# Start-up path of the RWKV and MoE kernel: batch-0 mixes shared among Scalar, Vector and Pool, key-weight low parts moved to Pool, and the second max scan and lead moved ahead of the slot loop

A Trainium2 kernel in raw Bass, reviewed for correctness before it was run.

## The reference

~~~python
import numpy as np
import jax
import jax.numpy as jnp
def _softmax(x, axis=-1):
    return jax.nn.softmax(x, axis=axis)
def _gelu(x):
    return jax.nn.gelu(x, approximate=True)
def _silu(x):
    return jax.nn.silu(x)
def _sigmoid(x):
    return jax.nn.sigmoid(x)
def _layernorm(x, axis=-1, eps=1e-05):
    m = jnp.mean(x, axis=axis, keepdims=True)
    v = jnp.var(x, axis=axis, keepdims=True)
    return (x - m) / jnp.sqrt(v + eps)
def _scatter_add(tgt, idx, src, axis=0):
    return tgt.at[idx].add(src)
def _segment_sum(src, seg, n):
    return jax.ops.segment_sum(src, seg, n)
kernel_name = 'mk_seq_postln_d1_jaxref_r4_98ecc4'
def setup_inputs(seed: int=0):
    np.random.seed(seed)
    _w = jnp.asarray
    def _L0_attn_setup():
        import jax, jax.numpy as jnp
        import numpy as np
        B, T, H = (4, 512, 512)
        def _wkv(time_decay, time_first, k, v):
            td = -jnp.exp(time_decay.astype(jnp.float32))
            tf = time_first.astype(jnp.float32)
            kT = jnp.swapaxes(k, 0, 1).astype(jnp.float32)
            vT = jnp.swapaxes(v, 0, 1).astype(jnp.float32)
            bd = (k.shape[0], k.shape[2])
            init = (jnp.zeros(bd, jnp.float32), jnp.zeros(bd, jnp.float32), jnp.full(bd, -1e+38, jnp.float32))
            def step(carry, kv_t):
                num, den, mx = carry
                kt, vt = kv_t
                mfo = jnp.maximum(mx, kt + tf)
                e1 = jnp.exp(mx - mfo)
                e2 = jnp.exp(kt + tf - mfo)
                out = (e1 * num + e2 * vt) / (e1 * den + e2)
                mfs = jnp.maximum(mx + td, kt)
                e1s = jnp.exp(mx + td - mfs)
                e2s = jnp.exp(kt - mfs)
                return ((e1s * num + e2s * vt, e1s * den + e2s, mfs), out)
            _, outT = jax.lax.scan(step, init, (kT, vT))
            return jnp.swapaxes(outT, 0, 1).astype(k.dtype)
        key = jax.random.key(seed)
        ks = jax.random.split(key, 10)
        s = 0.02
        return {'hidden': jax.random.normal(ks[0], (B, T, H), jnp.float32), 'time_decay': jax.random.normal(ks[1], (H,), jnp.float32), 'time_first': jax.random.normal(ks[2], (H,), jnp.float32), 'time_mix_key': jax.random.uniform(ks[3], (1, 1, H), jnp.float32), 'time_mix_value': jax.random.uniform(ks[4], (1, 1, H), jnp.float32), 'time_mix_receptance': jax.random.uniform(ks[5], (1, 1, H), jnp.float32), 'Wk': jax.random.normal(ks[6], (H, H), jnp.float32) * s, 'Wv': jax.random.normal(ks[7], (H, H), jnp.float32) * s, 'Wr': jax.random.normal(ks[8], (H, H), jnp.float32) * s, 'Wo': jax.random.normal(ks[9], (H, H), jnp.float32) * s}
    _L0_attn_in = _L0_attn_setup()
    def _L0_ffn_setup():
        import jax, jax.numpy as jnp
        import numpy as np
        H = 512
        E = 8
        K = 2
        I = 16
        key = jax.random.key(seed)
        k1, k2, k3, k4 = jax.random.split(key, 4)
        B, T = (2, 1024)
        x = jax.random.normal(k1, (B, T, H), dtype=jnp.float32)
        router_w = jax.random.normal(k2, (E, H), dtype=jnp.float32) / np.sqrt(H)
        down_w = jax.random.normal(k3, (E, I, H), dtype=jnp.float32) / np.sqrt(H)
        up_w = jax.random.normal(k4, (E, H, I), dtype=jnp.float32) / np.sqrt(I)
        return {'x': x, 'router_w': router_w, 'down_w': down_w, 'up_w': up_w}
    _L0_ffn_in = _L0_ffn_setup()
    _d = {'L0_attn_hidden': _L0_attn_in['hidden'], 'L0_attn_time_decay': _L0_attn_in['time_decay'], 'L0_attn_time_first': _L0_attn_in['time_first'], 'L0_attn_time_mix_key': _L0_attn_in['time_mix_key'], 'L0_attn_time_mix_value': _L0_attn_in['time_mix_value'], 'L0_attn_time_mix_receptance': _L0_attn_in['time_mix_receptance'], 'L0_attn_Wk': _L0_attn_in['Wk'], 'L0_attn_Wv': _L0_attn_in['Wv'], 'L0_attn_Wr': _L0_attn_in['Wr'], 'L0_attn_Wo': _L0_attn_in['Wo'], 'L0_ffn_router_w': _L0_ffn_in['router_w'], 'L0_ffn_down_w': _L0_ffn_in['down_w'], 'L0_ffn_up_w': _L0_ffn_in['up_w']}
    _x0 = _d['L0_attn_hidden']
    _d['L0_attn_hidden'] = jax.random.normal(jax.random.fold_in(jax.random.key(seed), 1), (8, 512, 512), dtype=_x0.dtype)
    del _x0
    return _d
def reference(L0_attn_hidden, L0_attn_time_decay, L0_attn_time_first, L0_attn_time_mix_key, L0_attn_time_mix_value, L0_attn_time_mix_receptance, L0_attn_Wk, L0_attn_Wv, L0_attn_Wr, L0_attn_Wo, L0_ffn_router_w, L0_ffn_down_w, L0_ffn_up_w):
    def _L0_attn_ref(hidden, time_decay, time_first, time_mix_key, time_mix_value, time_mix_receptance, Wk, Wv, Wr, Wo):
        import jax, jax.numpy as jnp
        import numpy as np
        B, T, H = (4, 512, 512)
        def _wkv(time_decay, time_first, k, v):
            td = -jnp.exp(time_decay.astype(jnp.float32))
            tf = time_first.astype(jnp.float32)
            kT = jnp.swapaxes(k, 0, 1).astype(jnp.float32)
            vT = jnp.swapaxes(v, 0, 1).astype(jnp.float32)
            bd = (k.shape[0], k.shape[2])
            init = (jnp.zeros(bd, jnp.float32), jnp.zeros(bd, jnp.float32), jnp.full(bd, -1e+38, jnp.float32))
            def step(carry, kv_t):
                num, den, mx = carry
                kt, vt = kv_t
                mfo = jnp.maximum(mx, kt + tf)
                e1 = jnp.exp(mx - mfo)
                e2 = jnp.exp(kt + tf - mfo)
                out = (e1 * num + e2 * vt) / (e1 * den + e2)
                mfs = jnp.maximum(mx + td, kt)
                e1s = jnp.exp(mx + td - mfs)
                e2s = jnp.exp(kt - mfs)
                return ((e1s * num + e2s * vt, e1s * den + e2s, mfs), out)
            _, outT = jax.lax.scan(step, init, (kT, vT))
            return jnp.swapaxes(outT, 0, 1).astype(k.dtype)
        shifted = jnp.pad(hidden, ((0, 0), (1, 0), (0, 0)))[:, :-1]
        key = hidden * time_mix_key + shifted * (1.0 - time_mix_key)
        value = hidden * time_mix_value + shifted * (1.0 - time_mix_value)
        rec = hidden * time_mix_receptance + shifted * (1.0 - time_mix_receptance)
        k = key @ Wk
        v = value @ Wv
        r = jax.nn.sigmoid(rec @ Wr)
        rwkv = _wkv(time_decay, time_first, k, v)
        return r * rwkv @ Wo
    def _L0_ffn_ref(x, router_w, down_w, up_w):
        import jax, jax.numpy as jnp
        import numpy as np
        H = 512
        E = 8
        K = 2
        I = 16
        logits = jnp.einsum('bth,eh->bte', x, router_w)
        weights = jax.nn.softmax(logits, axis=-1)
        top_w, top_idx = jax.lax.top_k(weights, K)
        topk_mask = jnp.sum(jax.nn.one_hot(top_idx, E, dtype=x.dtype), axis=-2)
        gate = weights * topk_mask
        h = jnp.einsum('bth,eih->beti', x, down_w)
        a = jax.nn.silu(h)
        expert_out = jnp.einsum('beti,ehi->beth', a, up_w)
        out = jnp.einsum('beth,bte->bth', expert_out, gate)
        return out
    x = L0_attn_hidden
    x = _layernorm(x + _L0_attn_ref(x, L0_attn_time_decay, L0_attn_time_first, L0_attn_time_mix_key, L0_attn_time_mix_value, L0_attn_time_mix_receptance, L0_attn_Wk, L0_attn_Wv, L0_attn_Wr, L0_attn_Wo), axis=-1)
    x = _layernorm(x + _L0_ffn_ref(x, L0_ffn_router_w, L0_ffn_down_w, L0_ffn_up_w), axis=-1)
    return x
_drawn_inputs = setup_inputs
def setup_inputs(seed=0):
    import zlib
    import numpy as np
    out = dict(_drawn_inputs(seed))
    spreads = {}
    factors = {'L0_attn_time_mix_key': 4.851,
     'L0_attn_time_mix_receptance': 5.471,
     'L0_attn_Wk': 3.529,
     'L0_attn_Wr': 3.493,
     'L0_attn_time_first': 3.13}
    for name, (base, spread) in spreads.items():
        noise = np.random.default_rng([zlib.crc32(name.encode()), seed]).standard_normal(out[name].shape)
        drawn = base * np.exp(spread * noise) if base else spread * noise
        out[name] = jnp.asarray(drawn.astype(out[name].dtype))
    for name, factor in factors.items():
        out[name] = (out[name] * factor).astype(out[name].dtype)
    return out
~~~

## The kernel before

This version passed the check below.

Parts that the change does not touch are left out, as marked.

~~~python
import math
from contextlib import ExitStack
import concourse.bass as bass
from concourse import mybir
F32 = mybir.dt.float32
F32R = mybir.dt.float32r
ALU = mybir.AluOpType
ACT = mybir.ActivationFunctionType
AX = mybir.AxisListType
NB, T, H = 8, 512, 512
C = H // 128
NT = T // 128
E, I = 8, 16
EI = E * I
HD = EI + E
U = NB * C
LAST = NB - 1
NEG = -1e38
EPS = 1e-5
NKT = 4
NRW = 7
CLIP = 22.0
E_CLIP = math.exp(-CLIP)
TABLES = "natural_log_exp_and_others"
def rwkv_moe_postln(nc, x, xt, vec, wk, wv, wr, wo, dr, up, tri, out):
    with ExitStack() as ctx:
        def sb(name, shape, dt=F32):
            return ctx.enter_context(nc.sbuf_tensor(name, shape, dt))
        def bank(name):
            return ctx.enter_context(nc.psum_tensor(name, [128, 512], F32))
        def sem(name):
            return ctx.enter_context(nc.semaphore(name))
        WKH, WKL = sb("WKH", [128, C, H], F32R), sb("WKL", [128, C, H], F32R)
        WVH, WVL = sb("WVH", [128, C, H], F32R), sb("WVL", [128, C, H], F32R)
        WRH, WRL = sb("WRH", [128, C, H], F32R), sb("WRL", [128, C, H], F32R)
        WOH, WOL = sb("WOH", [128, C, H], F32R), sb("WOL", [128, C, H], F32R)
        DR = sb("DR", [128, C, HD])
        IDN = sb("IDN", [128, 128])
        TRI = sb("TRI", [128, E * E])
        VEC = sb("VEC", [128, 5, C])
        CST = sb("CST", [128, 4, C])
        XT = sb("XT", [128, C, T + 1])
        XN = [sb(f"XN{i}", [128, NT, H]) for i in range(2)]
        D = sb("D", [128, C, T])
        KT = sb("KT", [128, NKT, T])
        KH, KL = sb("KH", [128, C, T], F32R), sb("KL", [128, C, T], F32R)
        VH, VL = sb("VH", [128, C, T], F32R), sb("VL", [128, C, T], F32R)
        RH, RL = sb("RH", [128, C, T], F32R), sb("RL", [128, C, T], F32R)
        M = sb("M", [128, T + 1])
        EX = sb("EX", [128, 2, T])
        NUM, DEN = sb("NUM", [128, T + 1]), sb("DEN", [128, T + 1])
        NU, DQ = sb("NU", [128, T]), sb("DQ", [128, T])
        JUNK = sb("JUNK", [128, T])
        RW = sb("RW", [128, NRW, T])
        TH, TL = sb("TH", [128, C, 128], F32R), sb("TL", [128, C, 128], F32R)
        HS = [sb(f"HS{i}", [128, NT, HD]) for i in range(2)]
        GS = sb("GS", [128, 3, NT * E])
        GM = sb("GM", [128, 3, NT])
        SUM1, SQ1, LV1, RS1, NM1 = (sb(n + "1", [128, 3 * NT]) for n in ("SUM", "SQ", "LV", "RS", "NM"))
        ST, MV = sb("ST", [128, 7, 6]), sb("MV", [128, 7, 2])
        SQ2, LV2, RS2 = (sb(n + "2", [128, 3 * NT]) for n in ("SQ", "LV", "RS"))
        SUMU, NMU, ZERO = sb("SUMU", [128, 1]), sb("NMU", [128, 1]), sb("ZERO", [128, 1])
        with ExitStack() as shared:
            X1T, AGT, UP = (shared.enter_context(nc.sbuf_tensor(n, d, F32)) for n, d in
                            (("X1T", [128, C, T]), ("AGT", [128, T]), ("UP", [128, H])))
        AGL, AGH, _ = sb("AGL", [128, T], F32R), sb("AGH", [128, T], F32R), sb("X1U", [128, 2, T])
        UPH, UPL = sb("UPH", [128, H], F32R), sb("UPL", [128, H], F32R)
        PK = [bank("PK0"), bank("PK1")]
        PV, PR = bank("PV"), bank("PR")
        PP, PH, PT, PU = bank("PP"), bank("PH"), bank("PT"), bank("PU")
        UPT = KT[:, 1, :]
        TD, NTD, CC, QB = (CST[:, i, :] for i in range(4))
        def full(b, which, c):
            if b == 0:
                flat = [h[:, :, :].rearrange("p n h -> p (n h)")[:, 0:T] for h in (DR, *HS)]
                return ((RW[:, 2, :], flat[0], JUNK[:, :], KT[:, 3, :]), [RW[:, 3 + i, :] for i in range(C)],
                        (AGT[:, :], UP[:, :], flat[1], flat[2]))[which][c]
            if which == 2:
                return D[:, c, :]
            return KT[:, (C * (2 * (b - 1) + which) + c) % NKT, :]
# ... lines 81 to 87 left out
        STEPS = [(b, 0, NT) for b in range(LAST)] + [(LAST, 0, NT // 2), (LAST, NT // 2, NT)]
# ... lines 89 to 111 left out
        PARTS = [Part(k) for k in range(len(STEPS))]
# ... lines 113 to 135 left out
        MEASURED = [NT * (LAST - 2) + 1, NT * LAST + 2, NT * LAST + 3]
        MEASURED1 = [NT * LAST + 1, NT * LAST + 3]
        FINISHED = [NT * LAST + 2, NT * LAST + 3]
# ... lines 139 to 145 left out
        FIRST, SPLIT = NT, NT * LAST
        ODD = 3 * C
        def by_pool(n):
            return n - (n >= ODD)
        def rw_at(u):
            b, c = divmod(u, C)
            return 2 * (C - 1) - c if b % 2 else c
        def half_at(b, c):
            return C - 1 - c if b % 2 else c
        def halved(t):
            return min(t, SPLIT) - FIRST
        def sems(names):
            return {n: sem("s_" + n) for n in names.split()}
        q = sems("vec ws00 ws01 ws02 ws10 ws11 ws12 ws20 ws21 ws22 wo dr up tri out0 out1 out2 out3 xt0 xt1 xt2 xt3 xn0 xn1 xn2 xn3 xm0 xm1 xm2 xm3 "
                 "rh rl7 woh wol wol1 th tl cm idn etd td cc hw lwk lwv lwr z0 d0 "
                 "d kt hi lo k v r kc vc rc m w rl eb ea eq den p num bb c e rr t g ln f rw "
                 "wo_ res st1 mv1 sq1 lv1 rs1 nm1 nrp tr x1t h hc gx gm gd gr gs gw gt ge gq ga gk gg "
                 "sa se sl sg sh agd agt agc up_ res2 st2 mv2 sq2 lv2 rs2 nrm2 fin fina upx upm upc uph upl upt utc agl rl1")
        block = ctx.enter_context(nc.Block())
        SLOTS = range(U)
        def tiles_of(s):
# ... lines 167 to 174 left out
            if s == U - 1:
                return LAST - 1
            return s // C - 2 if s % C == 1 and batch(s // C - 2) else None
        @block.sync
        def _(eng):
            def load_xt(b, c):
                if b:
                    eng.wait_ge(q["kt"], 3 * C * (b - 1) + 2 * C + c + 1)
                eng.dma_start(XT[:, c, 1:T + 1], xt[b, 128 * c:128 * c + 128, :]).then_inc(q[f"xt{c}"], 16)
            def load_xn(b, n):
                if b == LAST:
                    eng.wait_ge(q["kt"], 3 * C * NB)
                    eng.dma_start(XT[:, n, 1:T + 1], x[b, 128 * n:128 * n + 128, :]).then_inc(q[f"xt{n}"], 16)
                    return
                if b >= 2:
                    eng.wait_ge(q[f"out{n}"], 16 * (b - 1))
                eng.dma_start(XN[b % 2][:, n, :], x[b, 128 * n:128 * n + 128, :])\
                   .then_inc(q[f"x{'nm'[b % 2]}{n}"], 16)
            def store(b, n):
                if NT * b + n == FINISHED[0]:
                    eng.wait_ge(q["fin"], 1)
                else:
                    eng.wait_ge(q["nrm2"], normalised(NT * b + n))
                eng.dma_start(out[b, 128 * n:128 * n + 128, :], xn_at(NT * b + n)).then_inc(q[f"out{n}"], 16)
            def load_w(dst, src, s, lo=0, hi=H):
                eng.dma_start(dst[:, :, lo:hi], src.rearrange("(c p) n -> p c n", p=128)[:, :, lo:hi])\
                   .then_inc(q[s], 16)
            eng.dma_start(VEC[:, :, :], vec).then_inc(q["vec"], 16)
            load_xt(0, 0)
            load_xt(0, 1)
            load_w(X1T, wk, "ws00", 0, 128)
            load_xt(0, 2)
            load_xt(0, 3)
            for i, (lo, hi) in enumerate(((0, 128), (128, 256), (256, H))):
                if i:
                    load_w(X1T, wk, f"ws0{i}", lo, hi)
                load_w(XN[0], wv, f"ws1{i}", lo, hi)
                load_w(XN[1], wr, f"ws2{i}", lo, hi)
            for c in range(C):
                load_xt(1, c)
            eng.dma_start(TRI[:, :], tri).then_inc(q["tri"], 16)
            eng.wait_ge(q["lwk"], 2)
            eng.wait_ge(q["k"], C)
            load_w(X1T, wo, "wo")
            load_w(DR, dr, "dr", 0, HD)
            eng.wait_ge(q["lwv"], C)
            eng.wait_ge(q["v"], C)
            for n in range(NT):
                load_xn(0, n)
            for c in range(C):
                load_xt(2, c)
            eng.wait_ge(q["lwr"], C)
            eng.wait_ge(q["r"], C)
            for n in range(NT):
                load_xn(1, n)
            eng.dma_start(UP[:, :], up).then_inc(q["up"], 16)
            for b in range(1, LAST):
                if b == LAST - 1:
                    eng.wait_ge(q["lo"], by_pool(3 * C * (LAST - 1) + C + 2))
                    eng.dma_start(UPT, up).then_inc(q["upt"], 16)
                if b >= 2:
# ... lines 236 to 250 left out
            for n in range(NT):
                eng.wait_ge(q[f"out{n}"], 16 * NB)
        @block.tensor
        def _(eng):
            def whole(dst, stage, u, which):
                o = slice(128 * u, 128 * u + 128)
                eng.wait_ge(q[f"ws{which}{min(u, 2)}"], 16)
                for c in range(C):
                    if u == 0:
                        eng.wait_ge(q["kt"], C * which + c + 1)
                    last = eng.matmul(dst[:, :], stage[:, c, o], full(0, which, c), start=(c == 0), stop=(c == C - 1))
                return last
            def split(dst, weights, high, low, u, which, freed):
                b, j = divmod(u, C)
                o = slice(128 * j, 128 * j + 128)
                wh, wl = weights
                first = j == 0
                if b == 1:
                    eng.wait_ge(q["hw"], which + 1)
                    eng.wait_ge(q[("lwk", "lwv", "lwr")[which]], j + 1 if which else 2)
                for c in range(C):
                    if first:
                        eng.wait_ge(q["hi"], C * (3 * (b - 1) + which) + c + 1)
                    eng.matmul(dst[:, :], wh[:, c, o], high[:, c, :], start=(c == 0), stop=False)
                    eng.matmul(dst[:, :], wl[:, c, o], high[:, c, :], start=False, stop=False)
                    if first and C * (3 * (b - 1) + which) + c + 1 == ODD:
                        eng.wait_ge(q["rl1"], 1)
                    elif first:
                        eng.wait_ge(q["lo"], by_pool(C * (3 * (b - 1) + which) + c + 1))
                    last = eng.matmul(dst[:, :], wh[:, c, o], low[:, c, :], start=False, stop=(c == C - 1))
                    if j == C - 1 and c < C - 1:
# ... lines 282 to 292 left out
            def rec(u):
                eng.wait_ge(q["rw"], u)
                last = split(PR, (WRH, WRL), RH, RL, u, 2, "rc") if u >= C else whole(PR, XN[1], u, 2)
                last.then_inc(q["r"], 1)
            def by_high(t, chunks, high):
                for c in chunks:
                    eng.matmul(projected_at(t), high(c), WOH[:, c, :], start=(c == 0), stop=False)
                    eng.matmul(projected_at(t), high(c), WOL[:, c, :], start=False, stop=False)
            def by_low(t, chunks, low):
                for c in chunks:
                    last = eng.matmul(projected_at(t), low(c), WOH[:, c, :], start=False, stop=(c == C - 1))
                return last
            def project(t):
# ... lines 306 to 320 left out
                if t == FIRST:
                    eng.wait_ge(q["wol"], 1)
                    eng.wait_ge(q["wol1"], 1)
                eng.wait_ge(q["th"], halved(t + 1))
                by_high(t, range(C), lambda c: TH[:, half_at(b, c), :])
                eng.wait_ge(q["tl"], halved(t + 1))
                by_low(t, range(C), lambda c: TL[:, half_at(b, c), :]).then_inc(q["wo_"], 1)
            def tokens(t):
                return slice(128 * (t % NT), 128 * (t % NT) + 128)
            def project_high(t):
# ... lines 331 to 337 left out
                else:
                    eng.wait_ge(q["hc"], NT * LAST)
                eng.wait_ge(q["rh"], C - 1)
                by_high(t, range(C - 1), lambda c: KH[:, c, tokens(t)])
            def project_low(t):
                eng.wait_ge(q["rl7"], C - 1)
                by_low(t, range(C - 1), lambda c: KL[:, c, tokens(t)])
            def project_rest(t):
                eng.wait_ge(q["rh"], C)
                by_high(t, range(C - 1, C), lambda c: KH[:, c, tokens(t)])
                eng.wait_ge(q["rl7"], C)
                by_low(t, range(C - 1, C), lambda c: KL[:, c, tokens(t)]).then_inc(q["wo_"], 1)
            def turn(t):
                b, n = divmod(t, NT)
                if t == 0:
                    eng.wait_ge(q["idn"], 1)
                elif b < LAST:
                    eng.wait_ge(q["x1t"], t)
# ... lines 356 to 383 left out
            def ffn_turn(k):
                p = PARTS[k]
                eng.wait_ge(q["agd"], k + 1)
                if k > LAST:
                    eng.wait_ge(q["res"], NT * NB)
                elif k == LAST:
                    eng.wait_ge(q["res2"], NT * (LAST - 2) + 3)
# ... lines 391 to 400 left out
            def ffn_up(t):
# ... lines 402 to 427 left out
                    last = eng.matmul(up_at(t), AGL[:, o:o + 128], UPH[:, :], start=False, stop=True)
                else:
                    eng.wait_ge(q["utc"], 1)
                    last = eng.matmul(up_at(t), PARTS[k].agt[:, o:o + 128], UPT, start=True, stop=True)
                last.then_inc(q["up_"], 1)
            eng.wait_ge(q["z0"], 1)
            for _ in range(4):
                eng.matmul(PP[:, :], RW[:, 0, 0:128], RW[:, 0, :], start=True, stop=True)
            key(0)
            key(1)
            value(0)
            for s in SLOTS:
                b, j = divmod(s, C)
                t2, t3 = NT * (b - 2), NT * (b - 3)
# ... lines 442 to 508 left out
            ffn_turn(LAST + 1)
            ffn_up(t6 + 3)
            for t in range(t7, NT * NB):
                ffn_up(t)
        @block.scalar
        def _(eng):
            eng.preload_act_table_set(TABLES)
            def act(s, *a, **k):
                eng.activation(*a, **k).then_inc(q[s], 1)
            def decay_gates(u):
                j, w, ex = u % C, PK[u % 2], EX
                eng.wait_ge(q["w"], u + 1)
                if u:
# ... lines 522 to 524 left out
                if u == 0:
                    eng.wait_ge(q["cc"], 2)
                act("rl", ex[:, 0, :], w[:, :], ACT.Relu, scale=-1.0)
                act("rl", ex[:, 1, :], w[:, :], ACT.Relu, bias=QB[:, j:j + 1], scale=-1.0)
# ... lines 529 to 544 left out
            def factor(u):
                eng.wait_ge(q["ln"], u + 1)
                act("f", PR[:, :], PR[:, :], ACT.Exp, scale=-1.0)
            def highs(b, which, chunks=range(C)):
                high, done, freed = ((KH, "k", "kc"), (VH, "v", "vc"), (RH, "r", "rc"))[which]
                for c in chunks:
                    eng.wait_ge(q["kt"], C * (3 * b + which) + c + 1)
                    if b > 1 and c < C - 1:
                        eng.wait_ge(q[freed], (C - 1) * (b - 2) + c + 1)
                    elif b > 1:
                        eng.wait_ge(q[done], C * b)
                    act("hi", high[:, c, :], full(b, which, c), ACT.Copy)
            def spread(t):
                if t in MEASURED1:
# ... lines 559 to 569 left out
            def spread2(t, n=1):
# ... lines 571 to 575 left out
                else:
# ... lines 577 to 579 left out
                    eng.wait_ge(q["sq2"], squared(t + n - 1, MEASURED))
                    eng.activation(LV2[:, cols], SQ2[:, cols], ACT.Ln, bias=EPS, scale=1.0 / H).then_inc(q["lv2"], n)
                eng.wait_ge(q["lv2"], t + n)
                eng.activation(RS2[:, cols], LV2[:, cols], ACT.Exp, scale=-0.5).then_inc(q["rs2"], n)
            def square2(t, junk):
                eng.wait_ge(q["res2"], t + 1)
                act("sq2", junk, xn_at(t), ACT.Square, accum_out=SQ2[:, col(t)])
            def root2(t, n):
                cols = slice(col(t).start, col(t).start + n)
                eng.wait_ge(q["sq2"], squared(t + n - 1, MEASURED))
                eng.activation(LV2[:, cols], SQ2[:, cols], ACT.Ln, bias=EPS, scale=1.0 / H).then_inc(q["lv2"], n)
                eng.wait_ge(q["lv2"], t + n)
                eng.activation(RS2[:, cols], LV2[:, cols], ACT.Exp, scale=-0.5).then_inc(q["rs2"], n)
            def turned(t):
                eng.wait_ge(q["tr"], t + 1)
                if t == NT * LAST:
                    eng.wait_ge(q["lo"], by_pool(3 * C * LAST))
                elif t == FIRST:
                    eng.wait_ge(q["wol"], 1)
                    eng.wait_ge(q["wol1"], 1)
                elif t and t < FIRST:
                    eng.wait_ge(q["h"], t)
# ... lines 602 to 618 left out
            def ffn_in(k):
# ... lines 620 to 624 left out
                elif k == LAST - 1:
                    eng.wait_ge(q["lo"], by_pool(3 * C * LAST))
                act("sa", p.tiled(p.s1), p.hs[:, :, 0:EI], ACT.Relu, bias=CLIP)
                eng.wait_ge(q["gd"], k + 1)
# ... lines 629 to 635 left out
            def ffn_out(k):
# ... lines 637 to 642 left out
                act("agc", p.agt, p.turned_at, ACT.Copy)
            eng.wait_ge(q["vec"], 16)
            act("etd", NTD, VEC[:, 0, :], ACT.Exp)
            def high_weights(i):
                stage, high = ((X1T, WKH), (XN[0], WVH), (XN[1], WRH))[i]
                for n in range(3):
                    eng.wait_ge(q[f"ws{i}{n}"], 16)
                act("hw", high[:, :, :], stage[:, :, :], ACT.Copy)
            decay_gates(0)
            decay_exps(0)
            high_weights(0)
            high_weights(1)
            for s in SLOTS:
                b, j = divmod(s, C)
                t2, t3 = NT * (b - 2), NT * (b - 3)
# ... lines 658 to 766 left out
            spread2(t7 + 3)
            eng.wait_ge(q["rs2"], NT * NB)
            act("fina", xn_at(t7 + 3), xn_at(t7 + 3), ACT.Copy, scale=RS2[:, col(t7 + 3)])
            eng.wait_ge(q["fina"], 1)
            eng.dma_start(out[LAST, 128 * 3:128 * 4, :], xn_at(t7 + 3)).then_inc(q["out3"], 16)
        @block.vector
        def _(eng):
            def scan_max(u):
                j = u % C
                eng.wait_ge(q["k"], u + 1)
                eng.wait_ge(q["w"], u)
                eng.tensor_tensor_scan(M[:, 1:T + 1], TD[:, j:j + 1].to_broadcast([128, T]), PK[u % 2][:, :], NEG,
                                       ALU.add, ALU.max).then_inc(q["m"], 1)
            def lead(u):
                j, pk = u % C, PK[u % 2]
                eng.wait_ge(q["m"], u + 1)
                eng.scalar_tensor_tensor(out=pk[:, :], in0=pk[:, :], scalar=NTD[:, j:j + 1],
                                         in1=M[:, 0:T], op0=ALU.add, op1=ALU.subtract).then_inc(q["w"], 1)
            def scan_den(u):
                eng.wait_ge(q["eb"], u + 1)
# ... lines 787 to 790 left out
            def value_kept(u):
                b = EX[:, 0, :]
                eng.wait_ge(q["v"], u + 1)
                eng.wait_ge(q["den"], u + 1)
                eng.tensor_tensor(b, b, PV[:, :], ALU.mult).then_inc(q["p"], 1)
            def value_now(u):
                eng.wait_ge(q["eq"], u + 1)
                eng.wait_ge(q["p"], u + 1)
                eng.tensor_tensor(PV[:, :], EX[:, 1, :], PV[:, :], ALU.mult).then_inc(q["bb"], 1)
            def scan_num(u):
                eng.wait_ge(q["p"], u + 1)
# ... lines 802 to 804 left out
            def numerator(u):
                eng.wait_ge(q["num"], u + 1)
                eng.wait_ge(q["bb"], u + 1)
                eng.wait_ge(q["rw"], u)
                eng.tensor_tensor(NU[:, :], NUM[:, 0:T], PV[:, :], ALU.add).then_inc(q["c"], 1)
            def gate(u):
                eng.wait_ge(q["e"], u + 1)
                eng.wait_ge(q["t"], u + 1)
                eng.scalar_tensor_tensor(out=PR[:, :], in0=PR[:, :], scalar=E_CLIP, in1=DQ[:, :],
                                         op0=ALU.add, op1=ALU.mult).then_inc(q["g"], 1)
            def weigh(u):
                eng.wait_ge(q["f"], u + 1)
                eng.wait_ge(q["c"], u + 1)
                if u >= NRW:
                    over = NT * ((u - NRW) // C + 1)
                    if FIRST < over <= SPLIT:
                        eng.wait_ge(q["tl"], halved(over))
                    else:
                        eng.wait_ge(q["wo_"], over)
                eng.tensor_tensor(RW[:, rw_at(u), :], NU[:, :], PR[:, :], ALU.mult).then_inc(q["rw"], 1)
            def mix(b, which, c):
                if b:
                    eng.wait_ge(q["d"], C // 2 + C * (b - 1) + c + 1)
                else:
                    eng.wait_ge(q["d0" if c % 2 else "d"], c // 2 + 1)
                if b and which < 2:
                    i = C * (2 * (b - 1) + which) + c
                    if i >= NKT:
                        eng.wait_ge(q["lo"], by_pool(C * (3 * ((i - NKT) // (2 * C))) + (i - NKT) % (2 * C) + 1))
                if b == 1 and which == 0 and c == 3:
                    eng.wait_ge(q["k"], C)
                eng.scalar_tensor_tensor(out=full(b, which, c), in0=D[:, c, :], scalar=VEC[:, 2 + which, c:c + 1],
                                         in1=XT[:, c, 0:T], op0=ALU.mult, op1=ALU.add).then_inc(q["kt"], 1)
            def mixes(b, which, *chunks):
                if batch(b):
                    for c in chunks:
                        mix(b, which, c)
            def residual(t):
                b, n = divmod(t, NT)
                if b == LAST:
                    eng.wait_ge(q[f"xt{n}"], 16 * (NB + 1))
                else:
                    eng.wait_ge(q[f"x{'nm'[b % 2]}{n}"], 16 * (b // 2 + 1))
                eng.wait_ge(q["wo_"], t + 1)
                eng.scalar_tensor_tensor(out=xn_at(t), in0=projected_at(t), scalar=1.0, in1=xn_at(t), op0=ALU.mult,
                                         op1=ALU.add, accum_out=SUM1[:, col(t)]).then_inc(q["res"], 1)
            def residual2(t):
                eng.wait_ge(q["up_"], t + 1)
                eng.tensor_tensor(xn_at(t), up_at(t), xn_at(t), ALU.add).then_inc(q["res2"], 1)
            def moments(t):
                i = MEASURED1.index(t)
# ... lines 856 to 859 left out
            def finish(t):
                eng.wait_ge(q["rs2"], t + 1)
                eng.tensor_scalar(xn_at(t), xn_at(t), RS2[:, col(t)], None, ALU.mult).then_inc(q["fin"], 1)
            def moments2(t):
                i = MEASURED.index(t)
# ... lines 865 to 877 left out
            def gate_top(k):
# ... lines 879 to 889 left out
                elif k == LAST - 1:
                    eng.wait_ge(q["lo"], by_pool(3 * C * LAST))
                eng.tensor_tensor(eq, pick(2), pick(3), ALU.is_equal).then_inc(q["ge"], 1)
                eng.tensor_tensor(gt, pick(2), pick(3), ALU.is_gt).then_inc(q["gt"], 1)
                eng.wait_ge(q["ge"], k + 1)
                eng.tensor_tensor(eq, eq, tri, ALU.mult).then_inc(q["gq"], 1)
                eng.wait_ge(q["gx"], k + 1)
                eng.tensor_reduce(p.gm[1], p.tiled(p.gs[0]), AX.X, ALU.add).then_inc(q["gs"], 1)
                eng.wait_ge(q["gq"], k + 1)
                eng.wait_ge(q["gt"], k + 1)
                eng.tensor_tensor(p.gt, p.gt, p.eq, ALU.add).then_inc(q["ga"], 1)
                eng.wait_ge(q["gs"], k + 1)
                eng.reciprocal(p.gm[2], p.gm[1]).then_inc(q["gr"], 1)
                eng.wait_ge(q["ga"], k + 1)
                eng.tensor_reduce(p.tiled(p.gs[2]), gt, AX.X, ALU.add).then_inc(q["gk"], 1)
                eng.wait_ge(q["gr"], k + 1)
                eng.tensor_tensor(p.tiled(p.gs[1]), p.tiled(p.gs[0]), over(p.gm[2], p.n), ALU.mult)\
# ... lines 907 to 909 left out
                eng.scalar_tensor_tensor(out=p.gs[2], in0=p.gs[2], scalar=2.0, in1=p.gs[1],
                                         op0=ALU.is_lt, op1=ALU.mult).then_inc(q["gg"], 1)
            def gated_low(k):
                eng.wait_ge(q["agc"], k + 1)
                eng.tensor_tensor(AGL[:, :], PARTS[k].turned_at, AGH[:, :].bitcast(F32), ALU.subtract)\
                   .then_inc(q["agl"], 1)
            def silu(k):
                p = PARTS[k]
                eng.wait_ge(q["sg"], k + 1)
                eng.tensor_tensor(p.tiled(p.s1), p.tiled(p.s1), p.hs[:, :, 0:EI], ALU.mult).then_inc(q["sh"], 1)
                eng.wait_ge(q["sh"], k + 1)
                eng.wait_ge(q["gg"], k + 1)
                a, o = (s.rearrange("p (n i) -> p n i", i=I) for s in (p.s1, p.s2))
                eng.tensor_tensor(o, a, p.gs[2].unsqueeze(2).to_broadcast([128, p.n * E, I]), ALU.mult)\
                   .then_inc(q["agd"], 1)
            eng.memset(RW[:, 0, :], 0.0).then_inc(q["z0"], 1)
            eng.memset(M[:, 0:1], NEG).then_inc(q["z0"], 1)
            eng.memset(DEN[:, 0:1], 0.0).then_inc(q["z0"], 1)
            eng.memset(NUM[:, 0:1], 0.0).then_inc(q["z0"], 1)
            eng.wait_ge(q["z0"], 4)
            eng.wait_ge(q["etd"], 1)
            eng.tensor_scalar(TD, NTD, -1.0, None, ALU.mult).then_inc(q["td"], 1)
            eng.wait_ge(q["td"], 1)
            eng.tensor_tensor(CC, TD, VEC[:, 1, :], ALU.add).then_inc(q["cc"], 1)
            eng.wait_ge(q["cc"], 1)
            eng.tensor_scalar(QB, CC, -1.0, CLIP, ALU.mult, ALU.add).then_inc(q["cc"], 1)
            def difference(c):
                eng.wait_ge(q[f"xt{c}"], 16)
                if c == 1:
                    eng.wait_ge(q["cm"], 1)
                eng.tensor_tensor(D[:, c, :], XT[:, c, 1:T + 1], XT[:, c, 0:T], ALU.subtract).then_inc(q["d0"], 1)
            def low_weights(lo):
                eng.wait_ge(q["hw"], 1)
                eng.tensor_tensor(WKL[:, lo:lo + 2, :], X1T[:, lo:lo + 2, :], WKH[:, lo:lo + 2, :].bitcast(F32),
                                  ALU.subtract).then_inc(q["lwk"], 1)
            difference(1)
            mixes(0, 0, 0, 1)
            difference(3)
            mixes(0, 0, 2, 3)
            mixes(0, 1, 0, 1)
            scan_max(0)
            lead(0)
            mixes(0, 1, 2, 3)
            mixes(0, 2, 0, 1, 2, 3)
            for s in SLOTS:
                b, j = divmod(s, C)
                t2, t3 = NT * (b - 2), NT * (b - 3)
                now, past = tiles_of(s), tiles_of(s - 1)
                k = gated(s)
                scan_den(s)
# ... lines 960 to 975 left out
                if j == 3 and b:
                    mixes(b + 1, 2, 0)
                if j == 2 and s < U - 2 and batch(b - 2):
                    gated_low(b - 2)
                if C - 1 <= s < C * LAST:
                    gate(s)
                if s < U - 1:
                    scan_max(s + 1)
                    lead(s + 1)
                if k is not None and s < U - 1:
                    gate_top(k)
                if s == 2:
                    mixes(1, 0, 3)
# ... lines 989 to 994 left out
                if j == 2:
                    mixes(b + 1, 1, *(() if b else (0, 1)))
                if j == 3:
                    mixes(b + 1, 2, *((2, 3) if b else (0,)))
                if s == U - 1:
                    gate_scores(LAST - 1)
                if s < 2:
                    low_weights(2 * s)
                if s == C + 1:
                    eng.wait_ge(q["woh"], 1)
                    eng.tensor_tensor(WOL[:, 2:4, :], X1T[:, 2:4, :], WOH[:, 2:4, :].bitcast(F32), ALU.subtract)\
                       .then_inc(q["wol1"], 1)
                weigh(s)
                for t in now[:1]:
# ... lines 1009 to 1053 left out
        def _(eng):
            def difference(b, c):
                if b == 0 and c == 0:
                    eng.wait_ge(q["cm"], 1)
                eng.wait_ge(q[f"xt{c}"], 16 * (b + 1))
                if b >= 2:
                    n = 3 * C * (b - 2) + 2 * C + c + 1
                    eng.wait_ge(q["lo"], by_pool(n))
                    if n == ODD:
                        eng.wait_ge(q["rl1"], 1)
                eng.tensor_tensor(D[:, c, :], XT[:, c, 1:T + 1], XT[:, c, 0:T], ALU.subtract).then_inc(q["d"], 1)
            def lows(b, which, chunks=range(C)):
                hi, lo = ((KH, KL), (VH, VL), (RH, RL))[which]
                for c in chunks:
                    if C * (3 * (b - 1) + which) + c + 1 == ODD:
                        continue
                    eng.wait_ge(q["hi"], C * (3 * (b - 1) + which) + c + 1)
                    eng.tensor_tensor(lo[:, c, :], full(b, which, c), hi[:, c, :].bitcast(F32), ALU.subtract)\
                       .then_inc(q["lo"], 1)
            def silu(k):
                p = PARTS[k]
                eng.wait_ge(q["sg"], k + 1)
                eng.tensor_tensor(p.tiled(p.s1), p.tiled(p.s1), p.hs[:, :, 0:EI], ALU.mult).then_inc(q["sh"], 1)
                eng.wait_ge(q["sh"], k + 1)
                eng.wait_ge(q["gg"], k + 1)
# ... lines 1079 to 1081 left out
            def low_of_tile(t):
                b, n = divmod(t, NT)
                eng.wait_ge(q["th"], halved(t + 1))
                if t > FIRST:
                    eng.wait_ge(q["wo_"], t)
                i = NRW - C if b % 2 else 0
                eng.tensor_tensor(TL[:, :, :], RW[:, i:i + C, 128 * n:128 * n + 128], TH[:, :, :].bitcast(F32),
                                  ALU.subtract).then_inc(q["tl"], 1)
            def last_lows(*chunks):
                for c in chunks:
                    eng.wait_ge(q["rh"], c + 1)
                    eng.tensor_tensor(KL[:, c, :], RW[:, rw_at(C * LAST + c), :], KH[:, c, :].bitcast(F32), ALU.subtract)\
                       .then_inc(q["rl7"], 1)
            def denominator(u):
                eng.wait_ge(q["den"], u + 1)
                eng.wait_ge(q["eq"], u + 1)
                eng.wait_ge(q["g"], u)
                eng.tensor_tensor(DQ[:, :], DEN[:, 0:T], EX[:, 1, :], ALU.add).then_inc(q["e"], 1)
            def normalise(t):
                i = MEASURED1.index(t) if t in MEASURED1 else None
# ... lines 1102 to 1108 left out
            def normalise2(t):
                eng.wait_ge(q["rs2"], t + 1)
                eng.tensor_scalar(xn_at(t), xn_at(t), RS2[:, col(t)], ZERO[:, :], ALU.mult, ALU.add)\
                   .then_inc(q["nrm2"], 1)
            eng.memset(XT[:, :, 0:1], 0.0).then_inc(q["cm"], 1)
            eng.memset(IDN[:, :], 0.0).then_inc(q["cm"], 1)
            eng.memset(ZERO[:, :], 0.0).then_inc(q["cm"], 1)
            eng.wait_ge(q["cm"], 3)
            eng.affine_select(out=IDN[:, :], in_=IDN[:, :], compare_op=ALU.not_equal, fill=1.0, base=0,
                              pattern=[[-1, 128]], channel_multiplier=1).then_inc(q["idn"], 1)
            difference(0, 0)
            difference(0, 2)
            def low_weights(i, *blocks):
                stage, high, low, done = ((XN[0], WVH, WVL, "lwv"), (XN[1], WRH, WRL, "lwr"))[i - 1]
                eng.wait_ge(q["hw"], i + 1)
                for j in blocks:
                    o = slice(128 * j, 128 * j + 128)
                    eng.tensor_tensor(low[:, :, o], stage[:, :, o], high[:, :, o].bitcast(F32), ALU.subtract)\
                       .then_inc(q[done], 1)
            for s in SLOTS:
                b, j = divmod(s, C)
# ... lines 1130 to 1138 left out
                if C <= s < 2 * C - 2:
                    low_weights(2, s - C + 1)
                if s == C + 1:
                    eng.wait_ge(q["woh"], 1)
                    eng.tensor_tensor(WOL[:, 0:2, :], X1T[:, 0:2, :], WOH[:, 0:2, :].bitcast(F32), ALU.subtract)\
                       .then_inc(q["wol"], 1)
                if j == 0 and batch(b + 1):
                    for c in range(C):
                        difference(b + 1, c)
                if s == 1:
                    low_weights(1, *range(C))
                if j == 0 and batch(b - 3):
                    normalise2(t3 + 2)
                if j == 2 and batch(b + 1):
                    lows(b + 1, 0)
                if s == 2 * C - 2:
                    low_weights(2, C - 1)
                if j == 3 and batch(b + 1):
                    lows(b + 1, 1, range(2, C))
# ... lines 1158 to 1179 left out
                if s == 2 * C:
                    eng.wait_ge(q["upx"], 1)
                    eng.tensor_scalar(NMU[:, :], SUMU[:, :], -1.0 / H, None, ALU.mult).then_inc(q["upm"], 1)
                    eng.wait_ge(q["upm"], 1)
                    eng.tensor_scalar(UP[:, :], UP[:, :], NMU[:, :], None, ALU.add).then_inc(q["upc"], 1)
                if s == 2 * C + 1:
                    eng.wait_ge(q["uph"], 1)
                    eng.tensor_tensor(UPL[:, :], UP[:, :], UPH[:, :].bitcast(F32), ALU.subtract).then_inc(q["upl"], 1)
                if s == U - 3:
                    eng.wait_ge(q["upt"], 16)
                    eng.tensor_scalar(UPT, UPT, NMU[:, :], None, ALU.add).then_inc(q["utc"], 1)
                if s == U - 2:
                    last_lows(0, 1)
# ... lines 1193 to 1201 left out
def kernel(L0_attn_hidden, L0_attn_time_decay, L0_attn_time_first, L0_attn_time_mix_key,
# ... lines 1203 to 1225 left out
    args = [nc.dram_tensor("in_" + n, a.shape, mybir.dt.from_np(a.dtype), kind="ExternalInput").ap()
            for n, a in arrays.items()]
    out = nc.dram_tensor("out_0", (NB, T, H), F32, kind="ExternalOutput").ap()
# ... lines 1229 to 1232 left out
~~~

## The change

The change shortens the time before the first slot. For batch 0 the key mix becomes `x*mk + shifted*(1-mk)`: the Scalar engine makes the second product and Vector finishes it. The receptance mix becomes a Scalar product and a Pool add, and Pool makes all four differences. Pool also takes over the low halves of `Wk`, `VEC` is loaded from the Scalar queue, and Vector runs `scan_max(1)` and `lead(1)` before the slot loop. The waits on `kt`, `d` and `lwk` are renumbered to match.

~~~diff
--- before.py
+++ after.py
@@ -37,9 +37,9 @@
         DR = sb("DR", [128, C, HD])
         IDN = sb("IDN", [128, 128])
         TRI = sb("TRI", [128, E * E])
         VEC = sb("VEC", [128, 5, C])
-        CST = sb("CST", [128, 4, C])
+        CST = sb("CST", [128, 5, C])
         XT = sb("XT", [128, C, T + 1])
         XN = [sb(f"XN{i}", [128, NT, H]) for i in range(2)]
         D = sb("D", [128, C, T])
         KT = sb("KT", [128, NKT, T])
@@ -68,9 +68,9 @@
         PK = [bank("PK0"), bank("PK1")]
         PV, PR = bank("PV"), bank("PR")
         PP, PH, PT, PU = bank("PP"), bank("PH"), bank("PT"), bank("PU")
         UPT = KT[:, 1, :]
-        TD, NTD, CC, QB = (CST[:, i, :] for i in range(4))
+        TD, NTD, CC, QB, OMK = (CST[:, i, :] for i in range(5))
         def full(b, which, c):
             if b == 0:
                 flat = [h[:, :, :].rearrange("p n h -> p (n h)")[:, 0:T] for h in (DR, *HS)]
                 return ((RW[:, 2, :], flat[0], JUNK[:, :], KT[:, 3, :]), [RW[:, 3 + i, :] for i in range(C)],
@@ -151,14 +151,16 @@
             b, c = divmod(u, C)
             return 2 * (C - 1) - c if b % 2 else c
         def half_at(b, c):
             return C - 1 - c if b % 2 else c
+        def mixed(b, which, c):
+            return C * (3 * b + which) + c + 1 - (C if b else 0)
         def halved(t):
             return min(t, SPLIT) - FIRST
         def sems(names):
             return {n: sem("s_" + n) for n in names.split()}
         q = sems("vec ws00 ws01 ws02 ws10 ws11 ws12 ws20 ws21 ws22 wo dr up tri out0 out1 out2 out3 xt0 xt1 xt2 xt3 xn0 xn1 xn2 xn3 xm0 xm1 xm2 xm3 "
-                 "rh rl7 woh wol wol1 th tl cm idn etd td cc hw lwk lwv lwr z0 d0 "
+                 "rh rl7 woh wol wol1 th tl cm idn etd td cc hw lwk lwv lwr z0 om y rm r0 "
                  "d kt hi lo k v r kc vc rc m w rl eb ea eq den p num bb c e rr t g ln f rw "
                  "wo_ res st1 mv1 sq1 lv1 rs1 nm1 nrp tr x1t h hc gx gm gd gr gs gw gt ge gq ga gk gg "
                  "sa se sl sg sh agd agt agc up_ res2 st2 mv2 sq2 lv2 rs2 nrm2 fin fina upx upm upc uph upl upt utc agl rl1")
         block = ctx.enter_context(nc.Block())
@@ -177,14 +179,17 @@
             return s // C - 2 if s % C == 1 and batch(s // C - 2) else None
         @block.sync
         def _(eng):
             def load_xt(b, c):
-                if b:
-                    eng.wait_ge(q["kt"], 3 * C * (b - 1) + 2 * C + c + 1)
+                if b == 1:
+                    eng.wait_ge(q["kt"], mixed(0, 1, c))
+                    eng.wait_ge(q["r0"], c + 1)
+                elif b:
+                    eng.wait_ge(q["kt"], mixed(b - 1, 2, c))
                 eng.dma_start(XT[:, c, 1:T + 1], xt[b, 128 * c:128 * c + 128, :]).then_inc(q[f"xt{c}"], 16)
             def load_xn(b, n):
                 if b == LAST:
-                    eng.wait_ge(q["kt"], 3 * C * NB)
+                    eng.wait_ge(q["kt"], mixed(LAST, 2, C - 1))
                     eng.dma_start(XT[:, n, 1:T + 1], x[b, 128 * n:128 * n + 128, :]).then_inc(q[f"xt{n}"], 16)
                     return
                 if b >= 2:
                     eng.wait_ge(q[f"out{n}"], 16 * (b - 1))
@@ -198,9 +203,8 @@
                 eng.dma_start(out[b, 128 * n:128 * n + 128, :], xn_at(NT * b + n)).then_inc(q[f"out{n}"], 16)
             def load_w(dst, src, s, lo=0, hi=H):
                 eng.dma_start(dst[:, :, lo:hi], src.rearrange("(c p) n -> p c n", p=128)[:, :, lo:hi])\
                    .then_inc(q[s], 16)
-            eng.dma_start(VEC[:, :, :], vec).then_inc(q["vec"], 16)
             load_xt(0, 0)
             load_xt(0, 1)
             load_w(X1T, wk, "ws00", 0, 128)
             load_xt(0, 2)
@@ -212,9 +216,9 @@
                 load_w(XN[1], wr, f"ws2{i}", lo, hi)
             for c in range(C):
                 load_xt(1, c)
             eng.dma_start(TRI[:, :], tri).then_inc(q["tri"], 16)
-            eng.wait_ge(q["lwk"], 2)
+            eng.wait_ge(q["lwk"], C)
             eng.wait_ge(q["k"], C)
             load_w(X1T, wo, "wo")
             load_w(DR, dr, "dr", 0, HD)
             eng.wait_ge(q["lwv"], C)
@@ -256,9 +260,9 @@
                 o = slice(128 * u, 128 * u + 128)
                 eng.wait_ge(q[f"ws{which}{min(u, 2)}"], 16)
                 for c in range(C):
                     if u == 0:
-                        eng.wait_ge(q["kt"], C * which + c + 1)
+                        eng.wait_ge(q[("kt", "kt", "r0")[which]], c + 1 + (C if which == 1 else 0))
                     last = eng.matmul(dst[:, :], stage[:, c, o], full(0, which, c), start=(c == 0), stop=(c == C - 1))
                 return last
             def split(dst, weights, high, low, u, which, freed):
                 b, j = divmod(u, C)
@@ -266,9 +270,9 @@
                 wh, wl = weights
                 first = j == 0
                 if b == 1:
                     eng.wait_ge(q["hw"], which + 1)
-                    eng.wait_ge(q[("lwk", "lwv", "lwr")[which]], j + 1 if which else 2)
+                    eng.wait_ge(q[("lwk", "lwv", "lwr")[which]], j + 1)
                 for c in range(C):
                     if first:
                         eng.wait_ge(q["hi"], C * (3 * (b - 1) + which) + c + 1)
                     eng.matmul(dst[:, :], wh[:, c, o], high[:, c, :], start=(c == 0), stop=False)
@@ -430,10 +434,10 @@
                     eng.wait_ge(q["utc"], 1)
                     last = eng.matmul(up_at(t), PARTS[k].agt[:, o:o + 128], UPT, start=True, stop=True)
                 last.then_inc(q["up_"], 1)
             eng.wait_ge(q["z0"], 1)
-            for _ in range(4):
-                eng.matmul(PP[:, :], RW[:, 0, 0:128], RW[:, 0, :], start=True, stop=True)
+            for n in (T, T, T, T // 2):
+                eng.matmul(PP[:, 0:n], RW[:, 0, 0:128], RW[:, 0, 0:n], start=True, stop=True)
             key(0)
             key(1)
             value(0)
             for s in SLOTS:
@@ -511,8 +515,9 @@
             for t in range(t7, NT * NB):
                 ffn_up(t)
         @block.scalar
         def _(eng):
+            eng.dma_start(VEC[:, :, :], vec).then_inc(q["vec"], 16)
             eng.preload_act_table_set(TABLES)
             def act(s, *a, **k):
                 eng.activation(*a, **k).then_inc(q[s], 1)
             def decay_gates(u):
@@ -547,9 +552,9 @@
                 act("f", PR[:, :], PR[:, :], ACT.Exp, scale=-1.0)
             def highs(b, which, chunks=range(C)):
                 high, done, freed = ((KH, "k", "kc"), (VH, "v", "vc"), (RH, "r", "rc"))[which]
                 for c in chunks:
-                    eng.wait_ge(q["kt"], C * (3 * b + which) + c + 1)
+                    eng.wait_ge(q["kt"], mixed(b, which, c))
                     if b > 1 and c < C - 1:
                         eng.wait_ge(q[freed], (C - 1) * (b - 2) + c + 1)
                     elif b > 1:
                         eng.wait_ge(q[done], C * b)
@@ -647,8 +652,16 @@
                 stage, high = ((X1T, WKH), (XN[0], WVH), (XN[1], WRH))[i]
                 for n in range(3):
                     eng.wait_ge(q[f"ws{i}{n}"], 16)
                 act("hw", high[:, :, :], stage[:, :, :], ACT.Copy)
+            eng.wait_ge(q["om"], 1)
+            eng.wait_ge(q["cm"], 1)
+            for c in range(C):
+                eng.wait_ge(q[f"xt{c}"], 16)
+                act("y", full(0, 0, c), XT[:, c, 0:T], ACT.Copy, scale=OMK[:, c:c + 1])
+            for c in range(C):
+                eng.wait_ge(q["d"], c + 1)
+                act("rm", full(0, 2, c), D[:, c, :], ACT.Copy, scale=VEC[:, 4, c:c + 1])
             decay_gates(0)
             decay_exps(0)
             high_weights(0)
             high_weights(1)
@@ -822,20 +835,22 @@
                     else:
                         eng.wait_ge(q["wo_"], over)
                 eng.tensor_tensor(RW[:, rw_at(u), :], NU[:, :], PR[:, :], ALU.mult).then_inc(q["rw"], 1)
             def mix(b, which, c):
-                if b:
-                    eng.wait_ge(q["d"], C // 2 + C * (b - 1) + c + 1)
-                else:
-                    eng.wait_ge(q["d0" if c % 2 else "d"], c // 2 + 1)
+                eng.wait_ge(q["d"], C * b + c + 1)
                 if b and which < 2:
                     i = C * (2 * (b - 1) + which) + c
                     if i >= NKT:
                         eng.wait_ge(q["lo"], by_pool(C * (3 * ((i - NKT) // (2 * C))) + (i - NKT) % (2 * C) + 1))
                 if b == 1 and which == 0 and c == 3:
                     eng.wait_ge(q["k"], C)
                 eng.scalar_tensor_tensor(out=full(b, which, c), in0=D[:, c, :], scalar=VEC[:, 2 + which, c:c + 1],
                                          in1=XT[:, c, 0:T], op0=ALU.mult, op1=ALU.add).then_inc(q["kt"], 1)
+            def first_mix(c):
+                eng.wait_ge(q[f"xt{c}"], 16)
+                eng.wait_ge(q["y"], c + 1)
+                eng.scalar_tensor_tensor(out=full(0, 0, c), in0=XT[:, c, 1:T + 1], scalar=VEC[:, 2, c:c + 1],
+                                         in1=full(0, 0, c), op0=ALU.mult, op1=ALU.add).then_inc(q["kt"], 1)
             def mixes(b, which, *chunks):
                 if batch(b):
                     for c in chunks:
                         mix(b, which, c)
@@ -926,32 +941,24 @@
             eng.memset(M[:, 0:1], NEG).then_inc(q["z0"], 1)
             eng.memset(DEN[:, 0:1], 0.0).then_inc(q["z0"], 1)
             eng.memset(NUM[:, 0:1], 0.0).then_inc(q["z0"], 1)
             eng.wait_ge(q["z0"], 4)
+            eng.wait_ge(q["vec"], 16)
+            eng.tensor_scalar(OMK, VEC[:, 2, :], -1.0, 1.0, ALU.mult, ALU.add).then_inc(q["om"], 1)
             eng.wait_ge(q["etd"], 1)
             eng.tensor_scalar(TD, NTD, -1.0, None, ALU.mult).then_inc(q["td"], 1)
             eng.wait_ge(q["td"], 1)
             eng.tensor_tensor(CC, TD, VEC[:, 1, :], ALU.add).then_inc(q["cc"], 1)
             eng.wait_ge(q["cc"], 1)
             eng.tensor_scalar(QB, CC, -1.0, CLIP, ALU.mult, ALU.add).then_inc(q["cc"], 1)
-            def difference(c):
-                eng.wait_ge(q[f"xt{c}"], 16)
-                if c == 1:
-                    eng.wait_ge(q["cm"], 1)
-                eng.tensor_tensor(D[:, c, :], XT[:, c, 1:T + 1], XT[:, c, 0:T], ALU.subtract).then_inc(q["d0"], 1)
-            def low_weights(lo):
-                eng.wait_ge(q["hw"], 1)
-                eng.tensor_tensor(WKL[:, lo:lo + 2, :], X1T[:, lo:lo + 2, :], WKH[:, lo:lo + 2, :].bitcast(F32),
-                                  ALU.subtract).then_inc(q["lwk"], 1)
-            difference(1)
-            mixes(0, 0, 0, 1)
-            difference(3)
-            mixes(0, 0, 2, 3)
+            for c in range(C):
+                first_mix(c)
             mixes(0, 1, 0, 1)
             scan_max(0)
             lead(0)
             mixes(0, 1, 2, 3)
-            mixes(0, 2, 0, 1, 2, 3)
+            scan_max(1)
+            lead(1)
             for s in SLOTS:
                 b, j = divmod(s, C)
                 t2, t3 = NT * (b - 2), NT * (b - 3)
                 now, past = tiles_of(s), tiles_of(s - 1)
@@ -978,9 +985,9 @@
                 if j == 2 and s < U - 2 and batch(b - 2):
                     gated_low(b - 2)
                 if C - 1 <= s < C * LAST:
                     gate(s)
-                if s < U - 1:
+                if 0 < s < U - 1:
                     scan_max(s + 1)
                     lead(s + 1)
                 if k is not None and s < U - 1:
                     gate_top(k)
@@ -997,10 +1004,8 @@
                 if j == 3:
                     mixes(b + 1, 2, *((2, 3) if b else (0,)))
                 if s == U - 1:
                     gate_scores(LAST - 1)
-                if s < 2:
-                    low_weights(2 * s)
                 if s == C + 1:
                     eng.wait_ge(q["woh"], 1)
                     eng.tensor_tensor(WOL[:, 2:4, :], X1T[:, 2:4, :], WOH[:, 2:4, :].bitcast(F32), ALU.subtract)\
                        .then_inc(q["wol1"], 1)
@@ -1115,12 +1120,15 @@
             eng.memset(ZERO[:, :], 0.0).then_inc(q["cm"], 1)
             eng.wait_ge(q["cm"], 3)
             eng.affine_select(out=IDN[:, :], in_=IDN[:, :], compare_op=ALU.not_equal, fill=1.0, base=0,
                               pattern=[[-1, 128]], channel_multiplier=1).then_inc(q["idn"], 1)
-            difference(0, 0)
-            difference(0, 2)
+            for c in range(C):
+                difference(0, c)
+            for c in range(C):
+                eng.wait_ge(q["rm"], c + 1)
+                eng.tensor_tensor(full(0, 2, c), full(0, 2, c), XT[:, c, 0:T], ALU.add).then_inc(q["r0"], 1)
             def low_weights(i, *blocks):
-                stage, high, low, done = ((XN[0], WVH, WVL, "lwv"), (XN[1], WRH, WRL, "lwr"))[i - 1]
+                stage, high, low, done = ((X1T, WKH, WKL, "lwk"), (XN[0], WVH, WVL, "lwv"), (XN[1], WRH, WRL, "lwr"))[i]
                 eng.wait_ge(q["hw"], i + 1)
                 for j in blocks:
                     o = slice(128 * j, 128 * j + 128)
                     eng.tensor_tensor(low[:, :, o], stage[:, :, o], high[:, :, o].bitcast(F32), ALU.subtract)\
@@ -1141,13 +1149,16 @@
                 if s == C + 1:
                     eng.wait_ge(q["woh"], 1)
                     eng.tensor_tensor(WOL[:, 0:2, :], X1T[:, 0:2, :], WOH[:, 0:2, :].bitcast(F32), ALU.subtract)\
                        .then_inc(q["wol"], 1)
+                if s == 0:
+                    low_weights(0, 0, 1)
                 if j == 0 and batch(b + 1):
                     for c in range(C):
                         difference(b + 1, c)
                 if s == 1:
                     low_weights(1, *range(C))
+                    low_weights(0, 2, 3)
                 if j == 0 and batch(b - 3):
                     normalise2(t3 + 2)
                 if j == 2 and batch(b + 1):
                     lows(b + 1, 0)
~~~

## The check

The check is the build for the chip, then a run in the instruction-level simulator with its race detector on. The run must end, and the outputs must be finite and agree with the reference within bounds. The ways it can end:

A. it passes
B. a data race: two accesses to the same memory (SBUF, PSUM or DRAM) that nothing orders, a PSUM bank conflict among them
C. a semaphore race: a wait that different increments can meet, or an increment or clear that is not ordered with a wait and can change what the wait sees
D. deadlock or hang: instructions wait on each other for ever, whether the build finds the cycle, the simulator stops, or the run times out
E. NaN or inf turns up in an output or on the way
F. wrong values: finite, but they differ from the reference by more than the check allows
G. a read of memory that was never written or still holds another tile's data, or an access out of bounds
H. the build refuses the kernel: no space, an operand or instruction that the hardware rules do not allow, or a check of the builder such as low-precision accumulation
I. the chip stops the program with an error

## The review, before the run

**Count of `kt`.** Batch 0 now gives 4 increments in `first_mix` and 4 in `mixes(0, 1, …)`, so 8 instead of 12. `mixed` subtracts `C` for b > 0, so batch 1 starts at 9. The total is 8 + 7·12 = 92, and `mixed(LAST, 2, C - 1)` = 4·23 + 4 − 4 = 92, so the last-batch load into `XT` is reached. `highs`, `load_xt` and `load_xn` use `mixed`. `whole` waits for kt 1..4, kt 5..8 and r0 1..4. No visible wait keeps the old number.

**Count of `d`.** Pool now does four differences per batch. `mix` waits for `C * b + c + 1`, and `rm` waits for `c + 1`. Both agree, and `d0` is gone from the visible code.

**`XT` reuse.** Its batch-0 readers are `y`, `first_mix`, `difference(0, c)`, `mix(0, 1, c)` and the Pool add. The batch-1 load waits for `mixed(0, 1, c)` = 5 + c and r0 ≥ c + 1. The first covers the Vector reads, and `y` through `first_mix`; the second covers both Pool reads. Column 0 is ordered for Scalar by `cm` ≥ 1, and for Vector through `y`.

**`D` reuse.** `difference(1, c)` waits for xt ≥ 32, which follows `mix(0, 1, c)`. Pool has itself waited for `rm`, so the Scalar read is finished too.

**Borrowed buffers.**
- Key: `RW[:, 2]`, `DR`, `JUNK` and `KT[:, 3]` are written by `y`, then in place by `first_mix` after `y` ≥ c + 1. `DR` is reloaded after k ≥ 4. `mix(1, 0, 3)` waits for k ≥ 4. `weigh(2)` follows `scan_max(3)`, which waits for k ≥ 4.
- Receptance: `AGT`, `UP`, `HS0` and `HS1` go `rm`, then r0, then PE. The visible `UP` reload waits for r ≥ 4.

**Key low weights.** Pool gives 2 + 2 increments of `lwk` over 128-column blocks. PE waits for j + 1. The reload of `X1T` waits for `C` of `lwk` and of `k`. Pool reads `X1T` after `hw` ≥ 1, which stands behind all three weight loads. The tuple index is now `[i]`, so the calls with 1 and 2 keep their meaning.

**Deadlock.** Scalar waits for `om` (Vector after `vec` and `z0`), `cm`, `xt` and `d`; none needs a later Scalar step. Vector waits for `y`, then k ≥ 1. `scan_max(1)` needs k ≥ 2 and w ≥ 1. PE issues `key(1)` before `value(0)`, which needs kt 8, and Vector reaches kt 8 before `scan_max(1)`. Pool at s = 0 waits for `hw` ≥ 1, which Scalar reaches from w ≥ 1. Every scan index is covered once: 0 and 1 before the loop, 2..31 at s = 1..30.

**Least trusted place.** w reaches 2 before `scan_den(0)`, so `decay_gates(1)` may be released earlier. It overwrites `EX`, read by `scan_num(0)`, `value_now(0)` and `denominator(0)`. Safety rests on the three hidden lines under `if u:`. Three waits would match those three last readers, and the visible code states even same-engine dependencies. The wait that frees `PK0` for `key(2)` is hidden as well. `M` is safe, since `scan_max(1)` waits for w ≥ 1.

**Numerics.** `OMK` is 1 − mk, and zero at column 0 gives the padded shift. `D*mr + shifted` is the old receptance formula in two steps. Only rounding changes.

**Build.** `CST` grows by 16 bytes. The visible tensors sum to about 211,300 bytes per partition; the Trainium skill's "SBUF — State Buffer" page gives about 208 KiB usable, or 212,992. There are 131 named semaphores, against the 256 on the core, of which some are reserved. `ACT.Copy` with a per-partition scale is already used for `fina`. The shorter warm-up matmul stays inside the cleared row and one bank.

Chances: A 82%, B 7%, C 2%, D 4%, E 1%, F 1%, G 1%, H 2%, I 0%.

Forecast: A

## The result

The version passed the check. It also gave the right result on a Trainium2 chip.

## Which parts matter

Each of these was run through the same check:

- the change without its part at lines 181 to 216 (from `if b:`) of the kernel before: failed with a data race ("RaceCondition: Single-core race (core 0) / WRITE(VEC) without proper synchronization with prior op WRITE(VEC) that updates s_vec to 16, but this WRITE only waited on s_vec >= 0. Both are SDMA packets (numbered per (queue, engine) ring, over the whole run, in the order their producers registered them): prior is packets on HWDGE queue of SP (qSPDynamicHW) engines 0,1,2,3,4,5,6,7,8,9,10,11,12,13,14,15 (#0 on engine 0); current is packets on HWDGE queue of Activation (qActDynamicHW) engines 0,1,2,3,4,5,6,7,8,9,10,11,12,13,14,15 (#0 on engine 0): different DM")
- the change without its part at lines 260 to 515 (from `eng.wait_ge(q["kt"], C * which + c + 1)`) of the kernel before: deadlocked ("DeadlockException: Deadlock detected! / simulate(): machine quiescent with 46 timeline(s) still parked — deadlock: /   core 0 I-2680: parked on SemWait { wait: SyncWait { sync_type: semaphore, id: 100, ant_name: Some("s_vec"), wait_mode: sem_ge_imm, wait_value: Some(16), wait_reg: None }, receive_overhead_ns: 8 }")

## Why

The check and the chip run found no fault in the whole version. The runs with a part left out bear directly only on the `VEC` load; the rest below is read from the code.

**One load of `VEC`.** The change deletes `eng.dma_start(VEC[:, :, :], vec)` from Sync and adds it at the head of the Scalar block, so `vec` gets 16 exactly once.

- Without the part at lines 181 to 216, the Sync load stays beside the Scalar one. The detector reports two WRITE(VEC), the prior on the SP queue and the current on the Activation queue, the latter having waited only on s_vec >= 0.
- Without the part at lines 260 to 515, the Sync load is gone and the Scalar one never appears. Two waits ask for `vec` to reach 16. Scalar's stands before `act("etd", …)`, and Vector's stands after its `z0` memsets and before `OMK`. No code before or after them raises `vec`, so nothing can release them. The message shows a park on s_vec at 16, but the printed text does not name its engine.

**Renumbered `kt`.** Batch 0 raises `kt` 8 times: four in `first_mix` and four in `mixes(0, 1, …)`. Each later batch raises it 12 times, so the total is 92. `mixed(LAST, 2, C - 1)` is 92. The old `3 * C * NB` is 96, which would never be met. In `whole`, the old `C * which + c + 1` would ask for 9 to 12 for the receptance, counts that batch 1 produces. Neither slip was run alone; both lie inside the left-out parts, where `VEC` failed first.

**`XT` reuse.** `load_xt(1, c)` waits for `mixed(0, 1, c)` = 5 + c and for `r0` at c + 1. The first follows Vector's last read of chunk c. It also covers Scalar's read, because `first_mix` waited for `y`. The second follows Pool's add, and Pool's difference stands earlier in its code. Dropping the `r0` wait would leave the batch-1 DMA unordered with that add (not run).

**`D` reuse.** Scalar reads `D` for `rm`. Pool waits for every `rm` before the slot loop, so its later `difference(1, c)` cannot overtake that read. Vector's `mix(0, 1, c)` is covered through `kt`, `load_xt(1, c)` and `xt`.

**In-place mixes.** `y` then `first_mix`, and `rm` then Pool's add, write the same buffer twice. The waits on `y` and `rm` at c + 1 order the two writes. PE starts from `kt` and `r0`, the second writers.

**`X1T` reuse.** Pool now makes four `lwk` increments, two at s = 0 and two at s = 1. The `wo` load waits for `lwk` at `C`. With the old value 2 it could overwrite `X1T` while Pool reads the last two blocks (not run alone; the old value was also in the run without lines 181 to 216, which failed on `VEC`).

**Earlier `scan_max(1)` and `lead(1)`.** The scan waits for `w` at 1, so `lead(0)` has finished with `M`. The guard `if 0 < s < U - 1` keeps each index to one run; with the old guard, index 1 would run twice (not run).

**Numerics.** `x*mk + shifted*(1-mk)` is the reference form, and `D*mr + shifted` is the old formula in two steps.

**Not settled.** The waits of `decay_gates` after `if u:` are left out. The pass shows that the earlier `w` count caused no reported fault, but not which line protects `EX`.

## On a chip

The simulator pass alone would leave open timing that the run did not take and the rounding of the Scalar `ACT.Copy` products on silicon. This version also gave the right result on a Trainium2 chip, though nothing shown says how many runs or input draws that covers. The move of the `VEC` load keeps it on the hardware descriptor path, since the Trainium skill's "DMA: Bandwidth & Descriptors" page treats DMAs issued from SP and ACT alike there.

## The review in hindsight

The forecast was right. The deciding steps were the count "The total is 8 + 7·12 = 92" against the new last wait, the two-sided cover of `XT` by `kt` and `r0`, and the order of Scalar, Vector, PE and Pool at start-up. The doubt about `EX` was stated as resting on left-out lines and did not become a fault.

There are two real flaws. The review never counted the producers of `vec`, although the load moved between engines. It lists `vec` only among waits that do not need a later Scalar step. Both left-out runs failed on exactly that semaphore or buffer. The deleted Sync line and the added Scalar line show one producer.

The memory sum is also given without its condition. About 211,300 bytes is right only if `AGL`, `AGH`, `X1U`, `UPH` and `UPL` take the space of `X1T`, `AGT` and `UP`, which the `shared` stack releases. Counted separately, the total would be about 223,600. That sharing makes later tensors new writers of buffers the change reads in other places, and the review did not trace it.

## What to carry to other kernels

When a load moves from one engine's block to another, count its producers: two gave an unordered double write here, and none gave a deadlock on its semaphore. When a step stops raising a shared counter, recompute its total and check every absolute wait against it, the last one above all. When a reader moves to another engine, find the reload of its buffer and check that the reload waits, directly or through another engine's wait, for the new reader's last read of what it overwrites.
